# Reordering the layer-norm statistics, square roots and normalisation in the prologue of a hand-synchronised cross-attention kernel

A Trainium2 kernel in raw Bass, reviewed for correctness before it was run.

## The reference

~~~python
import numpy as np
import jax
import jax.numpy as jnp
def _softmax(x, axis=-1):
    return jax.nn.softmax(x, axis=axis)
def _gelu(x):
    return jax.nn.gelu(x, approximate=True)
def _silu(x):
    return jax.nn.silu(x)
def _sigmoid(x):
    return jax.nn.sigmoid(x)
def _layernorm(x, axis=-1, eps=1e-05):
    m = jnp.mean(x, axis=axis, keepdims=True)
    v = jnp.var(x, axis=axis, keepdims=True)
    return (x - m) / jnp.sqrt(v + eps)
def _scatter_add(tgt, idx, src, axis=0):
    return tgt.at[idx].add(src)
def _segment_sum(src, seg, n):
    return jax.ops.segment_sum(src, seg, n)
kernel_name = 'mk_xattn_seq_d1_seqx_r8_1ea554'
def setup_inputs(seed: int=0):
    np.random.seed(seed)
    _w = jnp.asarray
    def _rec_inputs():
        import jax
        import jax.numpy as jnp
        _rk = jax.random.key(seed)
        x = -0.000125 + 0.9999 * jax.random.normal(jax.random.fold_in(_rk, 1), (32, 56, 512), jnp.float32)
        _lenS = 56 - jax.random.randint(jax.random.fold_in(_rk, 7), (32,), 0, max(1, 56 // 4) + 1, jnp.int32)
        _lenS2 = 1500 - jax.random.randint(jax.random.fold_in(_rk, 8), (32,), 0, max(1, 1500 // 4) + 1, jnp.int32)
        _ctx_4096P = jax.random.normal(jax.random.fold_in(_rk, 11), (32, 16, 512), jnp.float32)
        _ctx_4096c = jax.random.dirichlet(jax.random.fold_in(_rk, 511), 0.3 * jnp.ones((16,), jnp.float32), (32, 1500))
        _ctx_4096t = jnp.einsum('bsk,bkd->bsd', _ctx_4096c, _ctx_4096P)
        _ctx_4096t = _ctx_4096t * jax.lax.rsqrt(jnp.mean(jnp.square(_ctx_4096t)) + 1e-12) * 0.953939
        ctx_4096 = 0.000227908 + 0.99994 * (_ctx_4096t + 0.3 * jax.random.normal(jax.random.fold_in(_rk, 611), (32, 1500, 512), jnp.float32))
        _validS = jnp.arange(56)[None, :] < _lenS[:, None]
        _validS2 = jnp.arange(1500)[None, :] < _lenS2[:, None]
        _causal = jnp.tril(jnp.ones((56, 56), dtype=bool))
        mask_BxS2_bf1 = jnp.ones((32, 1500), dtype=bool)
        return (x, ctx_4096, mask_BxS2_bf1)
    x, ctx_4096, mask_BxS2_bf1 = _rec_inputs()
    def _L0_xattn_setup():
        import jax, jax.numpy as jnp
        import numpy as np
        HIDDEN = 512
        HEADS = 32
        HEAD_DIM = HIDDEN // HEADS
        LN_EPS = 1e-05
        def _split_heads(x):
            B, S, _ = x.shape
            return x.reshape(B, S, HEADS, HEAD_DIM).transpose(0, 2, 1, 3)
        key = jax.random.key(seed)
        ks = jax.random.split(key, 7)
        B, S, SLOTS = (2, 512, 128)
        hidden_states = jax.random.normal(ks[0], (B, S, HIDDEN), dtype=jnp.float32)
        memory_keys = jax.random.normal(ks[1], (B, SLOTS, HIDDEN), dtype=jnp.float32)
        memory_values = jax.random.normal(ks[2], (B, SLOTS, HIDDEN), dtype=jnp.float32)
        attention_mask = jnp.ones((B, SLOTS), dtype=jnp.bool_)
        Wq = jax.random.normal(ks[3], (HIDDEN, HIDDEN), dtype=jnp.float32) / np.sqrt(HIDDEN)
        Wout = jax.random.normal(ks[4], (HIDDEN, HIDDEN), dtype=jnp.float32) / np.sqrt(HIDDEN)
        ln_gamma = jnp.ones((HIDDEN,), dtype=jnp.float32)
        ln_beta = jnp.zeros((HIDDEN,), dtype=jnp.float32)
        return dict(hidden_states=hidden_states, memory_keys=memory_keys, memory_values=memory_values, attention_mask=attention_mask, Wq=Wq, Wout=Wout, ln_gamma=ln_gamma, ln_beta=ln_beta)
    _L0_xattn_all = _L0_xattn_setup()
    _L0_xattn_in = {k: v for k, v in _L0_xattn_all.items() if k in ('Wq', 'Wout', 'ln_gamma', 'ln_beta')}
    del _L0_xattn_all
    return {'x': x, 'ctx_4096': ctx_4096, 'mask_BxS2_bf1': mask_BxS2_bf1, 'L0_xattn_Wq': _L0_xattn_in['Wq'], 'L0_xattn_Wout': _L0_xattn_in['Wout'], 'L0_xattn_ln_gamma': _L0_xattn_in['ln_gamma'], 'L0_xattn_ln_beta': _L0_xattn_in['ln_beta']}
def reference(x, ctx_4096, mask_BxS2_bf1, L0_xattn_Wq, L0_xattn_Wout, L0_xattn_ln_gamma, L0_xattn_ln_beta):
    import jax
    import jax.numpy as jnp
    def _L0_xattn_ref(hidden_states, memory_keys, memory_values, attention_mask, Wq, Wout, ln_gamma, ln_beta):
        import jax, jax.numpy as jnp
        import numpy as np
        HIDDEN = 512
        HEADS = 32
        HEAD_DIM = HIDDEN // HEADS
        LN_EPS = 1e-05
        def _split_heads(x):
            B, S, _ = x.shape
            return x.reshape(B, S, HEADS, HEAD_DIM).transpose(0, 2, 1, 3)
        residual = hidden_states
        mu = jnp.mean(hidden_states, axis=-1, keepdims=True)
        var = jnp.var(hidden_states, axis=-1, keepdims=True)
        x = (hidden_states - mu) * jax.lax.rsqrt(var + LN_EPS) * ln_gamma + ln_beta
        Q = _split_heads(x @ Wq.T)
        K = _split_heads(memory_keys)
        V = _split_heads(memory_values)
        scale = HEAD_DIM ** (-0.5)
        scores = jnp.einsum('bhsd,bhtd->bhst', Q, K) * scale
        mask = attention_mask[:, None, None, :]
        scores = jnp.where(mask, scores, -jnp.inf)
        probs = jax.nn.softmax(scores, axis=-1)
        attn = jnp.einsum('bhst,bhtd->bhsd', probs, V)
        B, _, S, _ = attn.shape
        attn = attn.transpose(0, 2, 1, 3).reshape(B, S, HIDDEN)
        out = attn @ Wout.T
        return residual + out
    x = _L0_xattn_ref(x, ctx_4096, ctx_4096, mask_BxS2_bf1, L0_xattn_Wq, L0_xattn_Wout, L0_xattn_ln_gamma, L0_xattn_ln_beta)
    return x
_drawn_inputs = setup_inputs
def setup_inputs(seed=0):
    import zlib
    import numpy as np
    out = dict(_drawn_inputs(seed))
    spreads = {'L0_xattn_ln_gamma': (1.0, 0.2), 'L0_xattn_ln_beta': (0.0, 0.315)}
    factors = {}
    for name, (base, spread) in spreads.items():
        noise = np.random.default_rng([zlib.crc32(name.encode()), seed]).standard_normal(out[name].shape)
        drawn = base * np.exp(spread * noise) if base else spread * noise
        out[name] = jnp.asarray(drawn.astype(out[name].dtype))
    for name, factor in factors.items():
        out[name] = (out[name] * factor).astype(out[name].dtype)
    return out
~~~

## The kernel before

This version deadlocked:

~~~text
DeadlockException: Deadlock detected!
simulate(): machine quiescent with 67 timeline(s) still parked — deadlock:
  core 0 I-1649: parked on SemWait { wait: SyncWait { sync_type: semaphore, id: 118, ant_name: Some("filled"), wait_mode: sem_ge_imm, wait_value: Some(14), wait_reg: None }, receive_overhead_ns: 8 }
  core 0 I-1651: parked on DeviceAcquire { device: Engine { engine: Activation, component: WAIT_STAGE }, role: OTHER, parts: DeviceParts { mask: 65535, mode: 0 } }
  core 0 I-1653: parked on DeviceAcquire { device: Engine { engine: Activation, component: WAIT_STAGE }, role: OTHER, parts: DeviceParts { mask: 65535, mode: 0 } }
  core 0 I-1655: parked on DeviceAcquire { device: Engine { engine: Activation, component: WAIT_STAGE }, role: OTHER, parts: DeviceParts { mask: 65535, mode: 0 } }
  core 0 I-1657: parked on DeviceAcquire { device: Engine { engine: Activation, component: WAIT_STAGE }, role: OTHER, parts: DeviceParts { mask: 65535, mode: 0 } }
  core 0 I-1659: parked on DeviceAcquire { device: Engine { engine: Activation, component: WAIT_STAGE }, role: OTHER, parts: DeviceParts { mask: 65535, mode: 0 } }
  core 0 I-1661: parked on DeviceAcquire { device: Engine { engine: Activation, component: WAIT_STAGE }, role: OTHER, parts: DeviceParts { mask: 65535, mode: 0 } }
  core 0 I-1663: parked on DeviceAcquire { device: Engine { engine: Activation, component: WAIT_STAGE }, role: OTHER, parts: DeviceParts { mask: 65535, mode: 0 } }
[cut]
~~~

~~~python
import concourse.bass as bass
from concourse import mybir
from contextlib import ExitStack
F32 = mybir.dt.float32
BF16 = mybir.dt.bfloat16
U8 = mybir.dt.uint8
ALU = mybir.AluOpType
ACT = mybir.ActivationFunctionType
AX_X = mybir.AxisListType.X
BATCH, QUERIES, HIDDEN = 32, 56, 512
CONTEXT, HEADS, HEAD_DIM = 1500, 32, 16
SCALE = float(HEAD_DIM) ** -0.5
LN_EPS = 1e-5
MASKED = 1e38
LOWEST = -3e38
BLOCKS, TILES_R, ROW = 4, 4, 32
PAIRS = BLOCKS * TILES_R
PAIR_Q = 2 * QUERIES
BANK_Q = BLOCKS * PAIR_Q
CHUNKS, CHUNK, LANES = 3, 4, 125
SLOTS = CHUNKS * CHUNK
KEYS = CHUNK * LANES
MAX_TILES = CHUNKS * PAIRS
AHEAD = 8
PROBS = 4
SUMS = SLOTS // 2
FINISH_SLOT, PROJ_SLOT = 3, 5
TOKENS = BATCH * QUERIES
UNIT_TILES = [1, 3, 4, 4, 4]
UNIT_AT = [sum(UNIT_TILES[:u]) for u in range(len(UNIT_TILES))]
UNITS = len(UNIT_TILES)
LN_TILES = sum(UNIT_TILES)
FILL_BANKS = [0, 1, 2, 3, 5]
CONSTS = 9
def build(nc, x, kt, ctx, mask_lanes, mask_rows, wq_t, wout_t, gamma, beta, out):
    with ExitStack() as stack:
        def sb(name, shape, dt=F32):
            return stack.enter_context(nc.sbuf_tensor(name, shape, dt))
        def sem(name):
            return stack.enter_context(nc.semaphore(name))
        mask_add = nc.dram_tensor("mask_add", [BATCH, CONTEXT], BF16, kind="Internal").ap()
        kT = sb("kT", [128, 2, CHUNKS, BLOCKS, CHUNK, LANES])
        v = sb("v", [128, CHUNKS, CHUNK, HIDDEN])
        probs = sb("probs", [128, PROBS, TILES_R, BANK_Q])
        sums = sb("sums", [128, 2, TILES_R, BANK_Q])
        qT = sb("qT", [128, BLOCKS, TOKENS])
        qd = sb("qd", [128, 2, BLOCKS, PAIR_Q])
        qdb = sb("qdb", [128, 2, BLOCKS, PAIR_Q], BF16)
        woutT = sb("woutT", [128, BLOCKS, HIDDEN])
        mask_bias = sb("mask_bias", [128, BATCH * SLOTS])
        mask_tile = sb("mask_tile", [128, 2, CONTEXT], BF16)
        masked = sb("masked", [128, KEYS], BF16)
        tile_max = sb("tile_max", [128, CHUNKS, PAIRS])
        neg_max = sb("neg_max", [128, 32], BF16)
        neg_maxT = sb("neg_maxT", [128, 32], BF16)
        max_rows = sb("max_rows", [128, 2, BANK_Q], BF16)
        den_inv = sb("den_inv", [128, BLOCKS, QUERIES])
        own = sb("own", [128, 2, BLOCKS, QUERIES])
        attnT = sb("attnT", [128, BLOCKS, PAIR_Q])
        x_res = sb("x_res", [128, HIDDEN])
        result = sb("result", [128, HIDDEN])
        ident = sb("ident", [128, 128])
        ones = sb("ones", [128, 2, ROW])
        ones_row = sb("ones_row", [128, LANES], BF16)
        block_of = sb("block_of", [128, 8])
        own_head = sb("own_head", [128, 2])
        stats = sb("stats", [128, LN_TILES, 6])
        mean_var = sb("mean_var", [128, LN_TILES, 2])
        rstd = sb("rstd", [128, LN_TILES])
        ln_weights = sb("ln_weights", [128, 2, BLOCKS])
        lanes_u8 = sb("lanes_u8", [128, BATCH * SLOTS], U8)
        rows_u8 = sb("rows_u8", [BATCH, CONTEXT], U8)
        rows_add = sb("rows_add", [BATCH, CONTEXT], BF16)
        probs_flat = probs[:].rearrange("p i r n -> p (i r n)")
        sums_flat = sums[:].rearrange("p i r n -> p (i r n)")
        def x_tile(t):
            if t < 14:
                return probs_flat[0:PAIR_Q, HIDDEN * t:HIDDEN * (t + 1)]
            return v[0:PAIR_Q, 1, t - 14, :]
        xT = [sums_flat[:, BLOCKS * BANK_Q * i:BLOCKS * BANK_Q * (i + 1)].rearrange("p (c n) -> p c n", c=BLOCKS)
              for i in range(2)]
        wqT = v[:, 2]
        ps = stack.enter_context(nc.psum_tensor("ps", [128, 8, 512], F32))
        acc = ps[:, 4, 0:BANK_Q].rearrange("p (g n) -> p g n", g=BLOCKS)
        den = ps[:, 5, 0:BLOCKS * QUERIES].rearrange("p (g n) -> p g n", g=BLOCKS)
        ring = [ps[:, 6, :], ps[:, 7, :]]
        consts = sem("consts")
        x_landed = [sem(f"x_landed{u}") for u in range(UNITS)]
        wq_landed = sem("wq_landed")
        wout_landed = sem("wout_landed")
        ln_landed = sem("ln_landed")
        mask_landed = sem("mask_landed")
        mask_added = sem("mask_added")
        mask_stored = sem("mask_stored")
        ln_stats = sem("ln_stats")
        ln_aggr = sem("ln_aggr")
        var_ready = sem("var_ready")
        std_ready = sem("std_ready")
        rstd_ready = sem("rstd_ready")
        x_normed = sem("x_normed")
        filled = sem("filled")
        drained = sem("drained")
        k_landed = [[sem(f"k_landed{p}{c}") for c in range(CHUNKS)] for p in range(2)]
        v_landed = [sem(f"v_landed{c}") for c in range(CHUNKS)]
        mask_tile_landed = [sem("mask_tile_landed0"), sem("mask_tile_landed1")]
        max_landed = [sem("max_landed0"), sem("max_landed1")]
        res_landed = sem("res_landed")
        qdb_ready = sem("qdb_ready")
        qd_ready = sem("qd_ready")
        tile_scored = sem("tile_scored")
        tile_taken = sem("tile_taken")
        neg_ready = sem("neg_ready")
        max_turned = sem("max_turned")
        scored = sem("scored")
        exped = sem("exped")
        pv_done = sem("pv_done")
        summed = sem("summed")
        den_done = sem("den_done")
        den_taken = sem("den_taken")
        heads_taken = sem("heads_taken")
        attn_ready = sem("attn_ready")
        projected = sem("projected")
        result_ready = sem("result_ready")
        result_stored = sem("result_stored")
        def nth(per, bt, extra):
            return bt[0] * (2 * per) + (per * bt[1] + extra)
        def nonzero(count):
            return not isinstance(count, int) or count > 0
        def later(bt, n):
            return (bt[0], bt[1] + n)
        def landed(bt, dmas):
            return bt[0] * (16 * dmas) + 16 * dmas * (bt[1] // 2 + 1)
        def batch_of(ap, bt):
            return ap[bass.ds(bt[0] * 2 + bt[1], 1)]
        x_rows = x.rearrange("(i b) s n -> i (b s) n", b=2)
        out_rows = out.rearrange("(i b) s n -> i (b s) n", b=2)
        def loop(eng, body):
            body(0, first=True, last=False)
            with eng.Fori(1, BATCH // 2 - 1) as i:
                body(i, first=False, last=False)
            body(BATCH // 2 - 1, first=False, last=True)
        def load_k(sp, bt, c):
            sp.dma_start(kT[:, bt[1] % 2, c].rearrange("p g k m -> p (g k m)"), batch_of(kt, bt)[0, c]
                         ).then_inc(k_landed[bt[1] % 2][c], 16)
        def load_v(sp, bt, c):
            src = batch_of(ctx, bt)[0, KEYS * c:KEYS * (c + 1), :].rearrange("(m k) n -> m k n", k=CHUNK)
            sp.dma_start(v[0:LANES, c], src).then_inc(v_landed[c], 16)
        def load_mask(sp, bt):
            sp.dma_start(mask_tile[0:PAIR_Q, bt[1] % 2, :], batch_of(mask_add, bt).broadcast_to([PAIR_Q, CONTEXT])
                         ).then_inc(mask_tile_landed[bt[1] % 2], 16)
        def load_max(sp, bt):
            sp.wait_ge(max_turned, nth(1, bt, 1))
            for q in range(4):
                w = min(32, PAIR_Q - 32 * q)
                for r in range(TILES_R):
                    dst = max_rows[ROW * r:ROW * r + 1, bt[1] % 2, :].rearrange("p (g n) -> p g n", g=BLOCKS)
                    at = 32 * q + BLOCKS * r
                    sp.dma_start(dst[:, :, 32 * q:32 * q + w], neg_maxT[at:at + BLOCKS, 0:w]
                                 ).then_inc(max_landed[bt[1] % 2], 16)
        MAX_DMAS = 4 * TILES_R
        def load_residual(sp, i):
            if nonzero(i):
                sp.wait_ge(result_ready, 2 * i)
            sp.dma_start(x_res[0:PAIR_Q, :], x_rows[bass.ds(i, 1)].rearrange("a p n -> (a p) n")
                         ).then_inc(res_landed, 16)
        def store_result(sp, i):
            sp.wait_ge(result_ready, 2 * i + 2)
            sp.dma_start(out_rows[bass.ds(i, 1)].rearrange("a p n -> (a p) n"), result[0:PAIR_Q, :]
                         ).then_inc(result_stored, 16)
        def score_tile(pe, bt, t, after_projection=None):
            c, g, r = t // PAIRS, t % PAIRS // TILES_R, t % TILES_R
            if t == 0:
                pe.wait_ge(qdb_ready, nth(1, bt, 1))
            if t % PAIRS == 0:
                pe.wait_ge(k_landed[bt[1] % 2][c], landed(bt, 1))
            free = nth(MAX_TILES, bt, t - 1)
            if after_projection is not None:
                pe.wait_ge(result_ready, after_projection)
            elif nonzero(free):
                pe.wait_ge(tile_taken, free)
            rows = slice(ROW * r, ROW * (r + 1))
            keys = kT[rows, bt[1] % 2, c, g].rearrange("p k m -> p (k m)").bitcast(BF16)
            keys = keys.rearrange("p (n h) -> p n h", h=2)[:, :, 1]
            nc.tensor.matmul(ring[t % 2][0:PAIR_Q, 0:KEYS], qdb[rows, bt[1] % 2, g, :], keys,
                             start=True, stop=True).then_inc(tile_scored, 1)
        def begin_scores(pe, bt, k):
            if k == 0:
                pe.wait_ge(max_landed[bt[1] % 2], landed(bt, MAX_DMAS))
                pe.wait_ge(qd_ready, nth(1, bt, 1))
            if nonzero(nth(SLOTS, bt, k)):
                pe.wait_ge(exped, nth(SLOTS, bt, k))
            for r in range(TILES_R):
                nc.tensor.matmul(ps[0:LANES, r, 0:BANK_Q], ones_row[ROW * r:ROW * r + 1, :],
                                 max_rows[ROW * r:ROW * r + 1, bt[1] % 2, :],
                                 start=True, stop=False, skip_group_check=True)
        def score_blocks(pe, bt, k, blocks):
            p, c = bt[1] % 2, k // CHUNK
            for g in blocks:
                for r in range(TILES_R):
                    rows = slice(ROW * r, ROW * (r + 1))
                    mm = nc.tensor.matmul(ps[0:LANES, r, PAIR_Q * g:PAIR_Q * (g + 1)],
                                          kT[rows, p, c, g, k % CHUNK, :], qd[rows, p, g, :],
                                          start=False, stop=True, skip_group_check=True)
                if g == BLOCKS - 1:
                    mm.then_inc(scored, 1)
        def times_values(pe, bt, k):
            c = k // CHUNK
            if k % CHUNK == 0:
                pe.wait_ge(v_landed[c], nth(16, bt, 16))
            if k == 0 and nonzero(nth(1, bt, 0)):
                pe.wait_ge(heads_taken, nth(1, bt, 0))
            for g in range(BLOCKS):
                for r in range(TILES_R):
                    col = 128 * g + ROW * r
                    mm = nc.tensor.matmul(acc[ROW * r:ROW * (r + 1), g, :], v[0:LANES, c, k % CHUNK, col:col + ROW],
                                          probs[0:LANES, k % PROBS, r, PAIR_Q * g:PAIR_Q * (g + 1)],
                                          start=(k == 0 and g == 0), stop=(k == SLOTS - 1),
                                          skip_group_check=True, tile_position=(0, ROW * r))
            mm.then_inc(pv_done, 1)
        def add_denominators(pe, bt, j):
            pe.wait_ge(summed, nth(SUMS, bt, j + 1))
            if j == 0 and nonzero(nth(1, bt, 0)):
                pe.wait_ge(den_taken, nth(1, bt, 0))
            for e in range(2):
                for r in range(TILES_R):
                    own_q = sums[0:LANES, j % 2, r, :].rearrange("p (g e q) -> p g e q", g=BLOCKS, e=2)[:, :, e, :]
                    mm = nc.tensor.matmul(den[ROW * r:ROW * (r + 1), :, :], ones[0:LANES, e, :], own_q,
                                          start=(j == 0 and e == 0), stop=(j == SUMS - 1 and e == 1),
                                          skip_group_check=True, tile_position=(0, ROW * r))
            mm.then_inc(den_done, 1)
        def project_out(pe, i, tiles_before):
            pe.wait_ge(attn_ready, 2 * i + 2)
            for half in range(2):
                pe.wait_ge(tile_taken, tiles_before + half - 1)
                for g in range(BLOCKS):
                    mm = nc.tensor.matmul(ring[half][0:PAIR_Q, 0:HIDDEN // 2], attnT[:, g, :],
                                          woutT[:, g, HIDDEN // 2 * half:HIDDEN // 2 * (half + 1)],
                                          start=(g == 0), stop=(g == BLOCKS - 1))
                mm.then_inc(projected, 1)
        def take_tile(dve, bt, t):
            c, j = t // PAIRS, t % TILES_R * BLOCKS + t % PAIRS // TILES_R
            if t == 0:
                dve.wait_ge(mask_tile_landed[bt[1] % 2], landed(bt, 1))
                if nonzero(nth(1, bt, 0)):
                    dve.wait_ge(neg_ready, nth(1, bt, 0))
            dve.wait_ge(tile_scored, nth(MAX_TILES, bt, t + 1))
            nc.vector.tensor_tensor_reduce(
                out=masked[0:PAIR_Q, :], in0=ring[t % 2][0:PAIR_Q, 0:KEYS],
                in1=mask_tile[0:PAIR_Q, bt[1] % 2, KEYS * c:KEYS * (c + 1)], scale=1.0, scalar=LOWEST,
                op0=ALU.add, op1=ALU.max, accum_out=tile_max[0:PAIR_Q, c, j:j + 1]).then_inc(tile_taken, 1)
        def take_max(dve, bt):
            dve.wait_ge(tile_taken, nth(MAX_TILES, bt, MAX_TILES))
            nc.vector.tensor_reduce(neg_max[0:PAIR_Q, 0:PAIRS], tile_max[0:PAIR_Q].rearrange("p c j -> p j c"),
                                    AX_X, ALU.max, negate=True).then_inc(neg_ready, 1)
            dve.wait_ge(neg_ready, nth(1, bt, 1))
            if nonzero(nth(1, bt, 0)):
                p = (bt[1] + 1) % 2
                dve.wait_ge(max_landed[p], landed(later(bt, -1), MAX_DMAS))
            nc.vector.transpose(neg_maxT[:, :], neg_max[:, :]).then_inc(max_turned, 1)
        def finish_heads(dve, bt):
            dve.wait_ge(den_done, nth(SUMS, bt, SUMS))
            nc.vector.reciprocal(den_inv[:], den).then_inc(den_taken, 1)
            dve.wait_ge(pv_done, nth(SLOTS, bt, SLOTS))
            if nonzero(nth(1, bt, 0)):
                dve.wait_ge(attn_ready, nth(1, bt, 0))
            dve.wait_ge(den_taken, nth(1, bt, 1))
            for e in range(2):
                ins = nc.vector.scalar_tensor_tensor(own[:, e], acc[:, :, QUERIES * e:QUERIES * (e + 1)],
                                                     own_head[:, e:e + 1], den_inv[:], ALU.mult, ALU.mult)
            ins.then_inc(heads_taken, 1)
        def add_residual(dve, i):
            dve.wait_ge(res_landed, 16 * i + 16)
            if nonzero(i):
                dve.wait_ge(result_stored, 16 * i)
            for half in range(2):
                cols = slice(HIDDEN // 2 * half, HIDDEN // 2 * (half + 1))
                dve.wait_ge(projected, 2 * i + half + 1)
                nc.vector.tensor_tensor(result[0:PAIR_Q, cols], ring[half][0:PAIR_Q, 0:HIDDEN // 2],
                                        x_res[0:PAIR_Q, cols], ALU.add).then_inc(result_ready, 1)
        def exp_slot(act, bt, k):
            if nonzero(nth(SLOTS, bt, k - PROBS + 1)):
                act.wait_ge(pv_done, nth(SLOTS, bt, k - PROBS + 1))
            used = nth(SUMS, bt, (k - PROBS) // 2 + 1)
            if nonzero(used):
                act.wait_ge(summed, used)
            act.wait_ge(scored, nth(SLOTS, bt, k + 1))
            at = bt[0] * (2 * SLOTS) + (SLOTS * bt[1] + k)
            nc.scalar.activation(probs[0:LANES, k % PROBS], ps[0:LANES, 0:TILES_R, 0:BANK_Q], ACT.Exp,
                                 bias=mask_bias[0:LANES, bass.ds(at, 1)], scale=SCALE).then_inc(exped, 1)
        def queries_of(bt):
            at = bt[0] * (2 * QUERIES) + QUERIES * bt[1]
            return qT[:, :, bass.ds(at, QUERIES)].unsqueeze(2).broadcast_to([128, BLOCKS, 2, QUERIES])
        def own_rows():
            return own_head[:, :].unsqueeze(1).unsqueeze(3).broadcast_to([128, BLOCKS, 2, QUERIES])
        def spread_q(pool, dst, bt):
            return nc.gpsimd.tensor_tensor(dst[:, bt[1] % 2].rearrange("p g (e q) -> p g e q", e=2),
                                           queries_of(bt), own_rows(), ALU.mult)
        def make_qdb(pool, bt):
            used = nth(MAX_TILES, later(bt, -1), 0)
            if nonzero(used):
                pool.wait_ge(tile_scored, used)
            spread_q(pool, qdb, bt).then_inc(qdb_ready, 1)
        def make_qd(pool, bt):
            used = nth(SLOTS, later(bt, -1), 0)
            if nonzero(used):
                pool.wait_ge(scored, used)
            spread_q(pool, qd, bt).then_inc(qd_ready, 1)
        def sum_two(pool, bt, j):
            used = nth(SUMS, bt, j - 1)
            if nonzero(used):
                pool.wait_ge(den_done, used)
            pool.wait_ge(exped, nth(SLOTS, bt, 2 * j + 2))
            a = 2 * j % PROBS
            nc.gpsimd.tensor_tensor(sums[0:LANES, j % 2], probs[0:LANES, a], probs[0:LANES, a + 1],
                                    ALU.add).then_inc(summed, 1)
        def add_heads(pool, bt):
            pool.wait_ge(heads_taken, nth(1, bt, 1))
            if bt[1] % 2 == 0:
                done = 2 * (bt[0] + bt[1] // 2)
                if nonzero(done):
                    pool.wait_ge(projected, done)
            at = QUERIES * (bt[1] % 2)
            nc.gpsimd.tensor_tensor(attnT[:, :, at:at + QUERIES], own[:, 0], own[:, 1], ALU.add).then_inc(attn_ready, 1)
        b0, b1, end = (0, 0), (0, 1), (BATCH // 2 - 1, 1)
        block = stack.enter_context(nc.Block())
        @block.sync
        def _(sp):
            def load_x(u):
                for t in range(UNIT_AT[u], UNIT_AT[u] + UNIT_TILES[u]):
                    sp.dma_start(x_tile(t), x_rows[t]).then_inc(x_landed[u], 16)
            load_x(0)
            for n, weight in enumerate((gamma, beta)):
                sp.dma_start(ln_weights[:, n, :], weight.rearrange("(c p) -> p c", p=128),
                             allow_slow_non_contiguous=True).then_inc(ln_landed, 16)
            sp.dma_start(wqT, wq_t.rearrange("(c p) n -> p c n", p=128)).then_inc(wq_landed, 16)
            sp.dma_start(rows_u8[:, :], mask_rows).then_inc(mask_landed, 16)
            sp.dma_start(lanes_u8[0:LANES, :], mask_lanes).then_inc(mask_landed, 16)
            load_k(sp, b0, 0)
            for u in range(1, UNITS):
                load_x(u)
            load_k(sp, b0, 1)
            load_k(sp, b0, 2)
            sp.wait_ge(mask_added, 1)
            sp.dma_start(mask_add, rows_add[:, :]).then_inc(mask_stored, 16)
            load_k(sp, b1, 0)
            sp.wait_ge(mask_stored, 16)
            load_mask(sp, b0)
            load_mask(sp, b1)
            load_v(sp, b0, 0)
            sp.dma_start(woutT[:, :, :], wout_t.rearrange("(c p) n -> p c n", p=128)).then_inc(wout_landed, 16)
            load_k(sp, b1, 1)
            load_k(sp, b1, 2)
            load_max(sp, b0)
            sp.wait_ge(filled, FILLS)
            load_v(sp, b0, 1)
            load_v(sp, b0, 2)
            def body(i, first, last):
                for o in range(2):
                    bt, nxt, nxt2 = (i, o), (i, o + 1), (i, o + 2)
                    final = last and o == 1
                    if not (first and o == 0):
                        if not final:
                            sp.wait_ge(scored, nth(SLOTS, bt, 0))
                            load_k(sp, nxt, 2)
                        sp.wait_ge(pv_done, nth(SLOTS, bt, 0))
                        load_v(sp, bt, 2)
                    if not last:
                        sp.wait_ge(tile_taken, nth(MAX_TILES, nxt, 0))
                        load_mask(sp, nxt2)
                        sp.wait_ge(scored, nth(SLOTS, bt, CHUNK))
                        load_k(sp, nxt2, 0)
                    if not final:
                        sp.wait_ge(pv_done, nth(SLOTS, bt, CHUNK))
                        load_v(sp, nxt, 0)
                    if o == 0 and not first:
                        store_result(sp, i - 1)
                    if o == 1:
                        load_residual(sp, i)
                    if not last:
                        sp.wait_ge(scored, nth(SLOTS, bt, 2 * CHUNK))
                        load_k(sp, nxt2, 1)
                    if not final:
                        sp.wait_ge(pv_done, nth(SLOTS, bt, 2 * CHUNK))
                        load_v(sp, nxt, 1)
                        load_max(sp, nxt)
            loop(sp, body)
            store_result(sp, BATCH // 2 - 1)
            sp.wait_ge(result_stored, 16 * (BATCH // 2))
        @block.gpsimd
        def _(pool):
            nc.gpsimd.memset(ident[:], 0.0).then_inc(consts, 1)
            pool.wait_ge(consts, 1)
            nc.gpsimd.affine_select(out=ident[:], in_=ident[:], compare_op=ALU.not_equal, fill=1.0, base=0,
                                    pattern=[[-1, 128]], channel_multiplier=1).then_inc(consts, 1)
            nc.gpsimd.memset(block_of[:], 1.0).then_inc(consts, 1)
            pool.wait_ge(consts, 3)
            nc.gpsimd.affine_select(out=block_of[:], in_=block_of[:], compare_op=ALU.is_ge, fill=0.0, base=0,
                                    pattern=[[-HEAD_DIM, 8]], channel_multiplier=1).then_inc(consts, 1)
            pool.wait_ge(consts, 4)
            nc.gpsimd.affine_select(out=block_of[:], in_=block_of[:], compare_op=ALU.is_ge, fill=0.0,
                                    base=HEAD_DIM - 1, pattern=[[HEAD_DIM, 8]],
                                    channel_multiplier=-1).then_inc(consts, 1)
            pool.wait_ge(consts, 5)
            nc.gpsimd.tensor_tensor(block_of[:, 0:4], block_of[:, 0:4], block_of[:, 4:8], ALU.add).then_inc(consts, 1)
            pool.wait_ge(consts, 6)
            nc.gpsimd.tensor_tensor(own_head[:], block_of[:, 0:2], block_of[:, 2:4], ALU.add).then_inc(consts, 1)
            nc.gpsimd.memset(ones_row[:], 1.0)
            nc.gpsimd.memset(neg_max[:], 0.0)
            nc.gpsimd.memset(ones[:], 0.0).then_inc(consts, 1)
            pool.wait_ge(consts, 8)
            nc.gpsimd.memset(ones[:, 0, 0:HEAD_DIM], 1.0)
            nc.gpsimd.memset(ones[:, 1, HEAD_DIM:ROW], 1.0).then_inc(consts, 1)
            pool.wait_ge(consts, CONSTS)
            pool.wait_ge(drained, q_drained(0))
            make_qdb(pool, b0)
            make_qd(pool, b0)
            make_qdb(pool, b1)
            def body(i, first, last):
                for o in range(2):
                    bt, nxt, nxt2 = (i, o), (i, o + 1), (i, o + 2)
                    final = last and o == 1
                    for j in range(SUMS):
                        sum_two(pool, bt, j)
                        if j == 0 and not final:
                            if first and o == 0:
                                pool.wait_ge(drained, FILLS)
                            make_qd(pool, nxt)
                        if j == 1 and not (first and o == 0):
                            add_heads(pool, later(bt, -1))
                        if j == 2 and not last:
                            make_qdb(pool, nxt2)
            loop(pool, body)
            add_heads(pool, end)
        @block.vector
        def _(dve):
            def statistics(u):
                dve.wait_ge(x_landed[u], 16 * UNIT_TILES[u])
                tiles = range(UNIT_AT[u], UNIT_AT[u] + UNIT_TILES[u])
                for t in tiles:
                    ins = nc.vector.bn_stats(stats[0:PAIR_Q, t, :], x_tile(t))
                ins.then_inc(ln_stats, 1)
                dve.wait_ge(ln_stats, u + 1)
                for t in tiles:
                    ins = nc.vector.bn_aggr(mean_var[0:PAIR_Q, t, :], stats[0:PAIR_Q, t, :])
                ins.then_inc(ln_aggr, 1)
                dve.wait_ge(ln_aggr, u + 1)
                ts = slice(UNIT_AT[u], UNIT_AT[u] + UNIT_TILES[u])
                nc.vector.tensor_scalar(rstd[0:PAIR_Q, ts], mean_var[0:PAIR_Q, ts, 1], LN_EPS, None,
                                        ALU.add).then_inc(var_ready, 1)
            def normalise(u):
                ts = slice(UNIT_AT[u], UNIT_AT[u] + UNIT_TILES[u])
                dve.wait_ge(std_ready, u + 1)
                nc.vector.reciprocal(rstd[0:PAIR_Q, ts], rstd[0:PAIR_Q, ts]).then_inc(rstd_ready, 1)
                dve.wait_ge(rstd_ready, u + 1)
                for t in range(UNIT_AT[u], UNIT_AT[u] + UNIT_TILES[u]):
                    ins = nc.vector.tensor_scalar(x_tile(t), x_tile(t), mean_var[0:PAIR_Q, t, 0:1],
                                                  rstd[0:PAIR_Q, t:t + 1], ALU.subtract, ALU.mult)
                ins.then_inc(x_normed, 1)
            statistics(0)
            normalise(0)
            dve.wait_ge(mask_landed, 32)
            nc.vector.tensor_scalar(rows_add[:, :], rows_u8[:, :], MASKED, -MASKED, ALU.mult, ALU.add
                                    ).then_inc(mask_added, 1)
            nc.vector.tensor_scalar(mask_bias[0:LANES, :], lanes_u8[0:LANES, :], MASKED, -MASKED, ALU.mult, ALU.add
                                    ).then_inc(mask_added, 1)
            for u in range(1, UNITS):
                statistics(u)
                normalise(u)
            dve.wait_ge(consts, CONSTS)
            for t in range(MAX_TILES):
                take_tile(dve, b0, t)
            take_max(dve, b0)
            for t in range(AHEAD):
                take_tile(dve, b1, t)
            def body(i, first, last):
                for o in range(2):
                    bt, nxt, nxt2 = (i, o), (i, o + 1), (i, o + 2)
                    final = last and o == 1
                    for k in range(SLOTS):
                        if k == FINISH_SLOT and not (first and o == 0):
                            finish_heads(dve, later(bt, -1))
                        if k == PROJ_SLOT and o == 0 and not first:
                            add_residual(dve, i - 1)
                        for n in range(4):
                            t = AHEAD + 4 * k + n
                            if t < MAX_TILES and not final:
                                take_tile(dve, nxt, t)
                            elif t >= MAX_TILES and not last:
                                if t == MAX_TILES:
                                    take_max(dve, nxt)
                                take_tile(dve, nxt2, t - MAX_TILES)
                        if last and o == 0 and k == SLOTS - 2:
                            take_max(dve, nxt)
            loop(dve, body)
            finish_heads(dve, end)
            add_residual(dve, BATCH // 2 - 1)
        @block.scalar
        def _(act):
            def std(u):
                ts = slice(UNIT_AT[u], UNIT_AT[u] + UNIT_TILES[u])
                act.wait_ge(var_ready, u + 1)
                nc.scalar.activation(rstd[0:PAIR_Q, ts], rstd[0:PAIR_Q, ts], ACT.Sqrt).then_inc(std_ready, 1)
            std(0)
            act.wait_ge(ln_landed, 32)
            for n, (kind, u, c) in enumerate(FILL_PLAN):
                w = PAIR_Q * UNIT_TILES[u]
                src = ps[:, FILL_BANKS[n % len(FILL_BANKS)], 0:w]
                act.wait_ge(filled, n + 1)
                if kind == "x":
                    nc.scalar.activation(xT[u % 2][:, c, 0:w], src, ACT.Identity, bias=ln_weights[:, 1, c:c + 1],
                                         scale=ln_weights[:, 0, c:c + 1]).then_inc(drained, 1)
                    if c == BLOCKS - 1 and u + 1 < UNITS:
                        std(u + 1)
                else:
                    nc.scalar.copy(qT[:, c, PAIR_Q * UNIT_AT[u]:PAIR_Q * UNIT_AT[u] + w], src).then_inc(drained, 1)
            act.wait_ge(mask_added, 2)
            def body(i, first, last):
                for o in range(2):
                    for k in range(SLOTS):
                        exp_slot(act, (i, o), k)
            loop(act, body)
        @block.tensor
        def _(pe):
            pe.wait_ge(consts, 2)
            tile = 0
            for n, (kind, u, c) in enumerate(FILL_PLAN):
                w = PAIR_Q * UNIT_TILES[u]
                bank = ps[:, FILL_BANKS[n % len(FILL_BANKS)], 0:w]
                if n >= len(FILL_BANKS):
                    pe.wait_ge(drained, n - len(FILL_BANKS) + 1)
                if kind == "x":
                    if c == 0:
                        pe.wait_ge(x_normed, u + 1)
                    for t in range(UNIT_TILES[u]):
                        mm = nc.tensor.transpose(bank[:, PAIR_Q * t:PAIR_Q * (t + 1)],
                                                 x_tile(UNIT_AT[u] + t)[:, 128 * c:128 * (c + 1)],
                                                 ident[0:PAIR_Q, 0:PAIR_Q])
                    mm.then_inc(filled, 1)
                    continue
                if c == 0:
                    pe.wait_ge(wq_landed, 16)
                    pe.wait_ge(drained, FILL_PLAN.index(("x", u, BLOCKS - 1)) + 1)
                for h in range(BLOCKS):
                    mm = nc.tensor.matmul(bank, wqT[:, h, 128 * c:128 * (c + 1)], xT[u % 2][:, h, 0:w],
                                          start=(h == 0), stop=(h == BLOCKS - 1))
                mm.then_inc(filled, 1)
                if u > 0:
                    for t in range(tile, min(tile + 4, MAX_TILES + AHEAD)):
                        if t < MAX_TILES:
                            score_tile(pe, b0, t)
                        else:
                            score_tile(pe, b1, t - MAX_TILES)
                    tile += 4
            pe.wait_ge(drained, FILLS)
            pe.wait_ge(consts, CONSTS)
            pe.wait_ge(wout_landed, 16)
            def tile_at(i, o, k, n, first, last):
                t = AHEAD + 4 * k + n
                if t < MAX_TILES:
                    if not (last and o == 1):
                        projected_before = o == 0 and k == PROJ_SLOT and n < 2 and not first
                        score_tile(pe, (i, o + 1), t, 2 * i - 1 + n if projected_before else None)
                elif not last:
                    score_tile(pe, (i, o + 2), t - MAX_TILES)
            def body(i, first, last):
                for o in range(2):
                    bt, prev = (i, o), (i, o - 1)
                    begun = not (first and o == 0)
                    for k in range(SLOTS):
                        if k == PROJ_SLOT and o == 0 and not first:
                            project_out(pe, i - 1, nth(MAX_TILES, (i, 1), AHEAD + 4 * k))
                        tile_at(i, o, k, 0, first, last)
                        if k % CHUNK == 0:
                            pe.wait_ge(k_landed[o][k // CHUNK], landed(bt, 1))
                        begin_scores(pe, bt, k)
                        score_blocks(pe, bt, k, (0, 1))
                        tile_at(i, o, k, 1, first, last)
                        score_blocks(pe, bt, k, (2, 3))
                        tile_at(i, o, k, 2, first, last)
                        if k >= 4 and k % 2 == 0:
                            add_denominators(pe, bt, k // 2 - 2)
                        elif k in (0, 2) and begun:
                            add_denominators(pe, prev, SUMS - 2 + k // 2)
                        if k > 0:
                            times_values(pe, bt, k - 1)
                        elif begun:
                            times_values(pe, prev, SLOTS - 1)
                        tile_at(i, o, k, 3, first, last)
            loop(pe, body)
            times_values(pe, end, SLOTS - 1)
            add_denominators(pe, end, SUMS - 2)
            add_denominators(pe, end, SUMS - 1)
            project_out(pe, BATCH // 2 - 1, BATCH * MAX_TILES)
FILL_PLAN = [(kind, u, c) for u in range(UNITS) for kind in ("x", "q") for c in range(BLOCKS)]
FILLS = len(FILL_PLAN)
def q_drained(u):
    return FILL_PLAN.index(("q", u, BLOCKS - 1)) + 1
def kernel(**inputs):
    import numpy as np
    import concourse.bacc as bacc
    from concourse.bass_utils import run_bass_kernel_spmd
    nc = bacc.Bacc("TRN2", target_bir_lowering=False, num_devices=1)
    ctx = np.ascontiguousarray(inputs["ctx_4096"])
    mask = np.ascontiguousarray(inputs["mask_BxS2_bf1"]).view(np.uint8)
    keys = ctx.reshape(BATCH, CHUNKS, LANES, CHUNK, BLOCKS, 128)
    lanes = mask.reshape(BATCH, CHUNKS, LANES, CHUNK)
    host = {
        "x": np.ascontiguousarray(inputs["x"]),
        "kt": np.ascontiguousarray(keys.transpose(0, 1, 5, 4, 3, 2)).reshape(BATCH, CHUNKS, 128, BLOCKS * KEYS),
        "ctx": ctx,
        "mask_lanes": np.ascontiguousarray(lanes.transpose(2, 0, 1, 3)).reshape(LANES, BATCH * SLOTS),
        "mask_rows": np.ascontiguousarray(lanes.transpose(0, 1, 3, 2)).reshape(BATCH, CONTEXT),
        "wq_t": np.ascontiguousarray(inputs["L0_xattn_Wq"].T),
        "wout_t": np.ascontiguousarray(inputs["L0_xattn_Wout"].T),
        "gamma": np.ascontiguousarray(inputs["L0_xattn_ln_gamma"]),
        "beta": np.ascontiguousarray(inputs["L0_xattn_ln_beta"]),
    }
    arrays, args = {}, []
    for name, a in host.items():
        arrays[f"in_{name}"] = a
        args.append(nc.dram_tensor(f"in_{name}", a.shape, mybir.dt.from_np(a.dtype), kind="ExternalInput").ap())
    out = nc.dram_tensor("out", [BATCH, QUERIES, HIDDEN], F32, kind="ExternalOutput").ap()
    build(nc, *args, out)
    r = run_bass_kernel_spmd(nc, [arrays], core_ids=[0])
    return r.results[0]["out"]
~~~

## The change

The kernel runs layer norm, the Q projection, a bf16 pass for row maxima, exact fp32 scores, exp, the value product and the output projection as one software pipeline across five engines, with hand-written semaphores. The change decouples the prologue. VectorE gathers the statistics of units 1 to 4 before it normalises any of them, and ScalarE takes all four remaining square roots in one group after unit 0's Q is drained. VectorE can then finish normalising before it starts on the max tiles.

~~~diff
--- before.py
+++ after.py
@@ -464,8 +464,9 @@
             nc.vector.tensor_scalar(mask_bias[0:LANES, :], lanes_u8[0:LANES, :], MASKED, -MASKED, ALU.mult, ALU.add
                                     ).then_inc(mask_added, 1)
             for u in range(1, UNITS):
                 statistics(u)
+            for u in range(1, UNITS):
                 normalise(u)
             dve.wait_ge(consts, CONSTS)
             for t in range(MAX_TILES):
                 take_tile(dve, b0, t)
@@ -508,12 +509,13 @@
                 act.wait_ge(filled, n + 1)
                 if kind == "x":
                     nc.scalar.activation(xT[u % 2][:, c, 0:w], src, ACT.Identity, bias=ln_weights[:, 1, c:c + 1],
                                          scale=ln_weights[:, 0, c:c + 1]).then_inc(drained, 1)
-                    if c == BLOCKS - 1 and u + 1 < UNITS:
-                        std(u + 1)
                 else:
                     nc.scalar.copy(qT[:, c, PAIR_Q * UNIT_AT[u]:PAIR_Q * UNIT_AT[u] + w], src).then_inc(drained, 1)
+                    if (u, c) == (0, BLOCKS - 1):
+                        for later_unit in range(1, UNITS):
+                            std(later_unit)
             act.wait_ge(mask_added, 2)
             def body(i, first, last):
                 for o in range(2):
                     for k in range(SLOTS):
~~~

## The check

The check is the build for the chip, then a run in the instruction-level simulator with its race detector on. The run must end, and the outputs must be finite and agree with the reference within bounds. The ways it can end:

A. it passes
B. a data race: two accesses to the same memory (SBUF, PSUM or DRAM) that nothing orders, a PSUM bank conflict among them
C. a semaphore race: a wait that different increments can meet, or an increment or clear that is not ordered with a wait and can change what the wait sees
D. deadlock or hang: instructions wait on each other for ever, whether the build finds the cycle, the simulator stops, or the run times out
E. NaN or inf turns up in an output or on the way
F. wrong values: finite, but they differ from the reference by more than the check allows
G. a read of memory that was never written or still holds another tile's data, or an access out of bounds
H. the build refuses the kernel: no space, an operand or instruction that the hardware rules do not allow, or a check of the builder such as low-precision accumulation
I. the chip stops the program with an error

## The review, before the run

**Prologue, the changed part.** The old stall is visible in the trace: ScalarE waited for `filled` 14. TensorE was held in a score tile on `tile_taken`, while VectorE waited for a `std_ready` that came only after later fills.

- `std(1..4)` now needs only `var_ready` 2..5. Those come from `statistics(1..4)`, which wait only for `x_landed[u]`, and SP issues those loads with no wait before them.
- `normalise(1..4)` needs only `std_ready` 2..5. VectorE therefore reaches `take_tile` without needing any fill after unit 0. This cycle is gone.
- `rstd`, `stats` and `mean_var` are sliced per unit, so grouping them creates no overlap.

**Other prologue checks, found safe.**
- Fill banks: `pe.wait_ge(drained, n - len(FILL_BANKS) + 1)` covers the five-bank cycle.
- `xT[u % 2]` reuse: the drain of unit u waits for a `filled` count that includes unit u-2's Q matmuls.
- x tiles in `probs` and `v[:, 1]`, and `wqT` in `v[:, 2]`: the first exp follows `pe.wait_ge(drained, FILLS)` through `scored`, and `load_v` of chunks 1 and 2 waits for `filled` FILLS.
- Score tiles: 64 places for 56 tiles. Tile t waits for `tile_taken` t-1, which frees its ring bank.
- `neg_max` is cleared in full before the 128x32 transpose. The `max_rows` columns are all written.
- The diff adds no new instruction form, and the old version built.

**Batch 0 of the main loop.** It completes.
- `exped` 12 needs `pv_done` 8 and `summed` 4, and both arrive.
- `add_denominators` for j = 0..3 runs at k = 4, 6, 8, 10, so `den_done` reaches 4.

**Batch 1, bt = (0,1), is the place that deserves the least trust.** TensorE's order is:
1. k=0: `add_denominators(pe, prev, 4)` brings `den_done` to 5. `times_values(prev, 11)` brings `pv_done` to 12. Tile 11 follows.
2. k=1: tiles 12, 13 and 14, then `times_values(pe, bt, 0)`. This executes `pe.wait_ge(heads_taken, nth(1, bt, 0))`, which is `heads_taken >= 1`.
3. k=2: `add_denominators(pe, prev, 5)`, the sixth `den_done`.

`heads_taken` is raised only in `finish_heads`. That function begins with `dve.wait_ge(den_done, nth(SUMS, bt, SUMS))`, which is 6 for batch 0. The sixth increment stands behind TensorE's own wait at k=1. TensorE waits for VectorE, and VectorE would wait for an instruction later in TensorE's stream.

A second cycle closes even earlier. VectorE calls `finish_heads` at `FINISH_SLOT = 3`, after it takes tiles 8 to 19 of batch 2. Tile 15 is scored by `tile_at(i, o, k, 3, ...)` at k=1, after the blocked `times_values`. `tile_scored` stops at 96+15 = 111 while VectorE waits for 112.

No other engine can release either wait. ScalarE soon stops for lack of `scored`, and Pool and SP stall behind TensorE too. With nothing left to fire, the simulator becomes quiescent with parked instructions.

**A later fault, not reached.** After the loop, `times_values(pe, end, SLOTS - 1)` reads `probs` slot 3 with no wait for the last exp. Inside the loop, `begin_scores` of the next slot supplies the `exped` wait, but the tail has no such call. `summed` is waited for only afterwards. This would be a race between ScalarE's write and TensorE's read if the run got that far.

**Numerics.** The bf16 maximum is only a softmax shift, so its error cancels. The mask bias is 0 for ones. The `start` flags on `acc` and `den` clear the bank once per quadrant, and the other blocks of `acc` then overwrite.

Chances: A 2%, B 4%, C 1%, D 90%, E 0.5%, F 1%, G 0.5%, H 0.5%, I 0.5%.

Forecast: D.

## The result

The version failed with a data race.

~~~text
RaceCondition: Single-core race (core 0)
WRITE(masked) without proper synchronization with prior op WRITE(masked) which is DVE instruction #61, but this WRITE is only synchronized with DVE instructions through #56.
Prior Instruction I-701 : DVE TENSOR_TENSOR_REDUCE_ADD_MAX wait:S[tile_scored]>=1 out=[dt.bfloat16@masked_set:[[500, 112], [1, 500]], dt.float32@tile_max_set:[[48, 112], [1, 1]]] in=[dt.float32@ps_set+3072:[[4096, 112], [1, 500]], dt.bfloat16@mask_tile_set:[[3000, 112], [1, 500]], -300000000000000000000000000000000000000, 1] isa_opcode=174 verify=True op_name=TENSOR_TENSOR_REDUCE_ADD_MAX rd1_en=True subdim=0 shape=CustomDveShape.TTSS imm2=0.0 row=1 perf_max=0 stateful=False 
Current Instruction I-703 : DVE TENSOR_TENSOR_REDUCE_ADD_MAX wait:S[tile_scored]>=2 out=[dt.bfloat16@masked_set:[[500, 112], [1, 500]], dt.float32@tile_max_set+4:[[48, 112], [1, 1]]] in=[dt.float32@ps_set+3584:[[4096, 112], [1, 500]], dt.bfloat16@mask_tile_set:[[3000, 112], [1, 500]], -300000000000000000000000000000000000000, 1] isa_opcode=174 verify=True op_name=TENSOR_TENSOR_REDUCE_ADD_MAX rd1_en=True subdim=0 shape=CustomDveShape.TTSS imm2=0.0 row=1 perf_max=0 stateful=False 
~~~

## The repair

A later version passed the same check. Against the failing version:

~~~diff
--- before.py
+++ after.py
@@ -49,13 +49,14 @@
         woutT = sb("woutT", [128, BLOCKS, HIDDEN])
         mask_bias = sb("mask_bias", [128, BATCH * SLOTS])
         mask_tile = sb("mask_tile", [128, 2, CONTEXT], BF16)
-        masked = sb("masked", [128, KEYS], BF16)
+        masked = sb("masked", [128, 2, KEYS], BF16)
         tile_max = sb("tile_max", [128, CHUNKS, PAIRS])
         neg_max = sb("neg_max", [128, 32], BF16)
         neg_maxT = sb("neg_maxT", [128, 32], BF16)
         max_rows = sb("max_rows", [128, 2, BANK_Q], BF16)
         den_inv = sb("den_inv", [128, BLOCKS, QUERIES])
         own = sb("own", [128, 2, BLOCKS, QUERIES])
+        heads = sb("heads", [128, BLOCKS, QUERIES])
         attnT = sb("attnT", [128, BLOCKS, PAIR_Q])
         x_res = sb("x_res", [128, HIDDEN])
         result = sb("result", [128, HIDDEN])
@@ -118,6 +119,7 @@
         den_done = sem("den_done")
         den_taken = sem("den_taken")
         heads_taken = sem("heads_taken")
+        heads_added = sem("heads_added")
         attn_ready = sem("attn_ready")
         projected = sem("projected")
         result_ready = sem("result_ready")
@@ -245,7 +247,7 @@
                     dve.wait_ge(neg_ready, nth(1, bt, 0))
             dve.wait_ge(tile_scored, nth(MAX_TILES, bt, t + 1))
             nc.vector.tensor_tensor_reduce(
-                out=masked[0:PAIR_Q, :], in0=ring[t % 2][0:PAIR_Q, 0:KEYS],
+                out=masked[0:PAIR_Q, t % 2, :], in0=ring[t % 2][0:PAIR_Q, 0:KEYS],
                 in1=mask_tile[0:PAIR_Q, bt[1] % 2, KEYS * c:KEYS * (c + 1)], scale=1.0, scalar=LOWEST,
                 op0=ALU.add, op1=ALU.max, accum_out=tile_max[0:PAIR_Q, c, j:j + 1]).then_inc(tile_taken, 1)
         def take_max(dve, bt):
@@ -257,17 +259,11 @@
                 p = (bt[1] + 1) % 2
                 dve.wait_ge(max_landed[p], landed(later(bt, -1), MAX_DMAS))
             nc.vector.transpose(neg_maxT[:, :], neg_max[:, :]).then_inc(max_turned, 1)
-        def finish_heads(dve, bt):
+        def invert_denominators(dve, bt):
+            if nonzero(nth(1, bt, 0)):
+                dve.wait_ge(attn_ready, nth(1, bt, 0))
             dve.wait_ge(den_done, nth(SUMS, bt, SUMS))
             nc.vector.reciprocal(den_inv[:], den).then_inc(den_taken, 1)
-            dve.wait_ge(pv_done, nth(SLOTS, bt, SLOTS))
-            if nonzero(nth(1, bt, 0)):
-                dve.wait_ge(attn_ready, nth(1, bt, 0))
-            dve.wait_ge(den_taken, nth(1, bt, 1))
-            for e in range(2):
-                ins = nc.vector.scalar_tensor_tensor(own[:, e], acc[:, :, QUERIES * e:QUERIES * (e + 1)],
-                                                     own_head[:, e:e + 1], den_inv[:], ALU.mult, ALU.mult)
-            ins.then_inc(heads_taken, 1)
         def add_residual(dve, i):
             dve.wait_ge(res_landed, 16 * i + 16)
             if nonzero(i):
@@ -287,6 +283,14 @@
             at = bt[0] * (2 * SLOTS) + (SLOTS * bt[1] + k)
             nc.scalar.activation(probs[0:LANES, k % PROBS], ps[0:LANES, 0:TILES_R, 0:BANK_Q], ACT.Exp,
                                  bias=mask_bias[0:LANES, bass.ds(at, 1)], scale=SCALE).then_inc(exped, 1)
+        def take_heads(act, bt):
+            act.wait_ge(pv_done, nth(SLOTS, bt, SLOTS))
+            if nonzero(nth(1, bt, 0)):
+                act.wait_ge(heads_added, nth(1, bt, 0))
+            for e in range(2):
+                ins = nc.scalar.activation(own[:, e], acc[:, :, QUERIES * e:QUERIES * (e + 1)], ACT.Copy,
+                                           scale=own_head[:, e:e + 1])
+            ins.then_inc(heads_taken, 1)
         def queries_of(bt):
             at = bt[0] * (2 * QUERIES) + QUERIES * bt[1]
             return qT[:, :, bass.ds(at, QUERIES)].unsqueeze(2).broadcast_to([128, BLOCKS, 2, QUERIES])
@@ -315,12 +319,16 @@
                                     ALU.add).then_inc(summed, 1)
         def add_heads(pool, bt):
             pool.wait_ge(heads_taken, nth(1, bt, 1))
+            nc.gpsimd.tensor_tensor(heads[:], own[:, 0], own[:, 1], ALU.add).then_inc(heads_added, 1)
+        def divide_heads(pool, bt):
+            pool.wait_ge(den_taken, nth(1, bt, 1))
             if bt[1] % 2 == 0:
                 done = 2 * (bt[0] + bt[1] // 2)
                 if nonzero(done):
                     pool.wait_ge(projected, done)
+            pool.wait_ge(heads_added, nth(1, bt, 1))
             at = QUERIES * (bt[1] % 2)
-            nc.gpsimd.tensor_tensor(attnT[:, :, at:at + QUERIES], own[:, 0], own[:, 1], ALU.add).then_inc(attn_ready, 1)
+            nc.gpsimd.tensor_tensor(attnT[:, :, at:at + QUERIES], heads[:], den_inv[:], ALU.mult).then_inc(attn_ready, 1)
         b0, b1, end = (0, 0), (0, 1), (BATCH // 2 - 1, 1)
         block = stack.enter_context(nc.Block())
         @block.sync
@@ -425,12 +433,15 @@
                             if first and o == 0:
                                 pool.wait_ge(drained, FILLS)
                             make_qd(pool, nxt)
+                        if j == 0 and not (first and o == 0):
+                            add_heads(pool, later(bt, -1))
                         if j == 1 and not (first and o == 0):
-                            add_heads(pool, later(bt, -1))
+                            divide_heads(pool, later(bt, -1))
                         if j == 2 and not last:
                             make_qdb(pool, nxt2)
             loop(pool, body)
             add_heads(pool, end)
+            divide_heads(pool, end)
         @block.vector
         def _(dve):
             def statistics(u):
@@ -479,7 +490,7 @@
                     final = last and o == 1
                     for k in range(SLOTS):
                         if k == FINISH_SLOT and not (first and o == 0):
-                            finish_heads(dve, later(bt, -1))
+                            invert_denominators(dve, later(bt, -1))
                         if k == PROJ_SLOT and o == 0 and not first:
                             add_residual(dve, i - 1)
                         for n in range(4):
@@ -493,7 +504,7 @@
                         if last and o == 0 and k == SLOTS - 2:
                             take_max(dve, nxt)
             loop(dve, body)
-            finish_heads(dve, end)
+            invert_denominators(dve, end)
             add_residual(dve, BATCH // 2 - 1)
         @block.scalar
         def _(act):
@@ -520,7 +531,10 @@
                 for o in range(2):
                     for k in range(SLOTS):
                         exp_slot(act, (i, o), k)
+                        if k == 0 and not (first and o == 0):
+                            take_heads(act, (i, o - 1))
             loop(act, body)
+            take_heads(act, end)
         @block.tensor
         def _(pe):
             pe.wait_ge(consts, 2)
@@ -589,6 +603,7 @@
                             times_values(pe, prev, SLOTS - 1)
                         tile_at(i, o, k, 3, first, last)
             loop(pe, body)
+            pe.wait_ge(exped, BATCH * SLOTS)
             times_values(pe, end, SLOTS - 1)
             add_denominators(pe, end, SUMS - 2)
             add_denominators(pe, end, SUMS - 1)
~~~

## Which parts matter

Each of these was run through the same check:

- only the part of the repair at lines 52 to 59 (from `masked = sb("masked", [128, KEYS], BF16)`) of the failing version: was refused by the build ("AssertionError: custom_op TENSOR_TENSOR_REDUCE_ADD_MAX: free size mismatch: AP[0] has 500 elements per partition, AP[1] has 1000 elements per partition /   line 626, in kernel: build(nc, *args, out) /   line 435, in build: @block.vector")
- only the part of the repair at lines 121 to 248 (from `attn_ready = sem("attn_ready")`) of the failing version: was refused by the build ("IndexError: too many indices for AP: access pattern is 2-dimensional, but 3 were indexed /   line 626, in kernel: build(nc, *args, out) /   line 435, in build: @block.vector")
- the repair without its part at lines 322 to 429 (from `at = QUERIES * (bt[1] % 2)`) of the failing version: deadlocked ("DeadlockException: Deadlock detected! / simulate(): machine quiescent with 42 timeline(s) still parked — deadlock: /   core 0 I-1087: parked on SemWait { wait: SyncWait { sync_type: semaphore, id: 148, ant_name: Some("attn_ready"), wait_mode: sem_ge_reg, wait_value: None, wait_reg: Some("DVE_tmp_1083") }, receive_overhead_ns: 11 }")

## Why

The fault is in `take_tile`, which the change does not touch. Every call writes its elementwise output to the same scratch, `out=masked[0:PAIR_Q, :]`, and `masked` has one slot: `sb("masked", [128, KEYS], BF16)`. Before that write VectorE waits only for `tile_scored`, plus the mask and `neg_ready` at t == 0.

What `tile_scored` carries follows from `score_tile`. There `free = nth(MAX_TILES, bt, t - 1)`, so TensorE scores tile t once `tile_taken` is t-1, when tiles 0 to t-2 are done. That is right for `ring[t % 2]`, which has two banks. It is one tile short for a scratch with one slot, because this wait does not order tile t's write after tile t-1's. For batch 0, tile 1, `free` is 0 and TensorE does not wait on `tile_taken` at all.

The message's numbers fit.
- VectorE issues 5 instructions for unit 0, 2 for the mask, 7 + 9 + 9 + 9 = 34 for the statistics of units 1 to 4, and 4 + 5 + 5 + 5 = 19 to normalise them. That makes 60, so #61 is the first tile, I-701 with `S[tile_scored]>=1`.
- #56 is the reciprocal of unit 4. `dve.wait_ge(rstd_ready, u + 1)` behind it is VectorE's last wait on its own work before the tiles.
- I-703 is tile 1. Its PSUM input and its accumulator column are disjoint from tile 0's: `ps_set+3072` against `+3584`, and `tile_max_set` against `+4`. Both tiles read the same `mask_tile` slice, which is no conflict. Of the bytes written, only `masked` overlaps.

The earlier version stopped before this line. On TensorE, tile 2 waits for `tile_taken` 1. On VectorE, the first `take_tile` stands behind `normalise(3)`, which waits for `std_ready` 4. On ScalarE, `std(3)` stands behind fills that TensorE issues after tile 2. The change breaks that cycle, so the first pair of tiles runs and the race shows.

Two lines of the repair remove it: `masked` becomes `[128, 2, KEYS]`, and the output becomes `masked[0:PAIR_Q, t % 2, :]`. Tile t then reuses the slot of tile t-2, which the `tile_taken` wait covers. `MAX_TILES` is 48, so parity runs on across batches. The two tiles that wait on `result_ready` instead follow `project_out`'s own `tile_taken` waits. This is a real ordering, not a silenced check.

Each of the two lines without the other (each in a part that also holds one new declaration) was refused by the build, one for 500 against 1000 elements and the other for one index too many. The repair without its part at lines 322 to 429 holds both lines. It reported no race and parked VectorE on `attn_ready` with a register value, so inside the loop and past the prologue's tiles. That deadlock belongs to the partial edit: its loop never calls `divide_heads`, the only place that raises `attn_ready`.

The rest has nothing to do with this message. By the code it removes two later faults of the failing version (not run).
- In the trip for batch 1, TensorE's `times_values` at k=1 waits for `heads_taken` 1. VectorE raises it in `finish_heads` only after `den_done` 6, and TensorE's sixth `add_denominators` stands at k=2, after that wait. The new `take_heads` on ScalarE does not wait for `den_done`: it waits for `pv_done` and, after batch 0, for `heads_added`.
- `pe.wait_ge(exped, BATCH * SLOTS)` orders the last `times_values` after the last exp.

No run holds the two `masked` lines alone, so what the checker would report next in that version is not settled.

## On a chip

By the code this version would hang at batch 1 on a chip too. To the reported race probably only the checker objects: in the code nothing ever reads `masked`, and the maxima go through `accum_out` to separate columns of `tile_max`, so whichever write lands last changes no result. No chip run is shown. The Trainium skill's page "VectorE: DVE Perf Modes" warns that VectorE's drain does not make a same-engine read-after-write safe, so the same gap on a scratch that is read could return stale data.

## The review in hindsight

The gap is at the step "Tile t waits for `tile_taken` t-1, which frees its ring bank." The statement is true, but it was applied to the ring bank only. `take_tile` reads the ring bank and a slice of `mask_tile`, and writes a `tile_max` column and `masked`. The review never mentions `masked`. Its own number gives the answer: `tile_taken` at t-1 covers tiles up to t-2, while `masked` has a single slot last written by t-1. For tile 1 of batch 0 there is no wait on `tile_taken` at all. Both are readable in `free = nth(MAX_TILES, bt, t - 1)` and `out=masked[0:PAIR_Q, :]`.

Nor does the review check one `take_tile` write against the next on VectorE itself.

The analysis of the old prologue stall, and of how the change removes it, was right. The deadlock at batch 1 is sound by the code, and the repair's move of the head work to ScalarE removes it, as `pe.wait_ge(exped, BATCH * SLOTS)` removes the tail race. Both lie behind the fault that stopped the run, and 4% for B was far too low.

## What to carry to other kernels

When a semaphore handshake covers a ring of n slots, check every other buffer that a VectorE consumer writes each trip against the same count: with fewer than n slots it needs another wait or an explicit drain, and whatever reads it needs a check of its own. A throwaway output beside an accumulator counts. Check two VectorE instructions in a row that write the same bytes for an ordering as well, since the race detector tracked VectorE against itself here. When a change removes an early deadlock, review the code behind it as if it were new, because the deadlocked run did not reach it.
